# A change to a kernel

A Trainium2 kernel in Tile for eight cores. Each change is traced through the code before it is run; then its result is given, and at the end why.

## The inputs

From the reference program:

~~~python
kernel_name = 'mk_xattn_ffn_d1_seqx_r4_4e5ba6'
~~~

The reference program's inputs, by name, type and shape, before any split over the cores:

~~~text
x: bfloat16 [8, 112, 256]
ctx_768: bfloat16 [8, 375, 192]
L0_xattn_Wq: bfloat16 [256, 256]
L0_xattn_bq: bfloat16 [256]
L0_xattn_Wk: bfloat16 [192, 256]
L0_xattn_bk: bfloat16 [256]
L0_xattn_Wv: bfloat16 [192, 256]
L0_xattn_bv: bfloat16 [256]
L0_xattn_Wo: bfloat16 [256, 256]
L0_xattn_bo: bfloat16 [256]
L0_ffn_W_exp: bfloat16 [256, 1024]
L0_ffn_b_exp: bfloat16 [1024]
L0_ffn_up_weights: bfloat16 [10, 512, 2, 2]
L0_ffn_up_bias: bfloat16 [1024]
L0_ffn_down_weights: bfloat16 [10, 512, 2, 2]
L0_ffn_W_con: bfloat16 [1024, 256]
L0_ffn_b_con: bfloat16 [256]
L0_ffn_down_bias: bfloat16 [256]
~~~

## The kernel

This version passes the check below.

~~~python
import numpy as np
import ml_dtypes
import concourse.bass as bass
from concourse import masks, mybir
BF = mybir.dt.bfloat16
F32 = mybir.dt.float32
ALU = mybir.AluOpType
ACTF = mybir.ActivationFunctionType
T, D, S, CK, H, DH = 112, 256, 375, 192, 16, 16
KP, NCH = 125, 3
I32 = mybir.dt.int32
ET = mybir.EngineType
LENG = [ET.PE, ET.Activation, ET.DVE]
ENGS = {ET.PE, ET.Activation, ET.DVE, ET.Pool, ET.SP}
ALLC = ("core_a", "core_b", "hbm")
def input_shard_spec():
    return {
        "x": (ALLC, None, None),
        "ctx_768": (ALLC, None, None),
        "L0_ffn_W_exp": (None, ALLC),
        "L0_ffn_b_exp": (ALLC,),
        "L0_ffn_up_bias": (ALLC,),
    }
def _block_consts():
    c = np.zeros((128, 7 * 128 + 127), np.float32)
    b, r = np.arange(128)[:, None] // 64, np.arange(128)[:, None] % 64
    i = np.arange(128)[None, :]
    for s in range(7):
        c[:, 128 * s : 128 * s + 128] = ((i >> (s + 1)) == (r >> s)) & (((i >> s) & 1) == b)
        n = 1 << s
        c[:, 896 + n - 1 : 896 + 2 * n - 1] = (r % n) == np.arange(n)[None, :]
    return c.astype(ml_dtypes.bfloat16)
def _sel_consts():
    c = np.zeros((8, 24, 4, 28), np.float32)
    for core in range(8):
        k0, k1, k2 = core & 1, (core >> 1) & 1, core >> 2
        for i0 in range(2):
            c[core, 8 + 2 * k1 + k0, 2 * k2 + i0, i0] = 1
            c[core, 12 + 2 * k2 + k1, 2 * i0 + k0, 14 + i0] = 1
            for i1 in range(2):
                c[core, 4 + 2 * i0 + k0, 2 * k1 + i1, 2 + 2 * i1 + i0] = 1
                c[core, 12 + 4 + 2 * k2 + i0, 2 * i1 + k1, 14 + 2 + 2 * i1 + i0] = 1
                for i2 in range(2):
                    c[core, 2 * i0 + i1, 2 * k0 + i2, 6 + 4 * i2 + 2 * i1 + i0] = 1
                    c[core, 12 + 8 + 2 * i1 + i0, 2 * i2 + k2, 14 + 6 + 4 * i2 + 2 * i1 + i0] = 1
    return c.reshape(8 * 24, 112).astype(ml_dtypes.bfloat16)
SAFE = 72.0
PIECES = ((0, 16), (16, 48), (48, 80), (80, 112))
QUARTER = float(0x3E800000)
def kernel(tc, ins, outs):
    nc = tc.nc
    out = outs[0]
    V, A, G, PE, SP = nc.vector, nc.scalar, nc.gpsimd, nc.tensor, nc.sync
    consts = _block_consts()
    ctab = nc.inline_tensor(np.ascontiguousarray(consts[:, 0:896]), name="ctab")
    dtab = nc.inline_tensor(np.ascontiguousarray(consts[:, 896:]), name="dtab")
    stab = nc.inline_tensor(_sel_consts(), name="stab")
    with (
        tc.sbuf_pool(name="sb", bufs=1) as sb,
        tc.psum_pool(name="ps", bufs=2) as psS,
        tc.psum_pool(name="po", bufs=1) as psO,
        tc.psum_pool(name="pm", bufs=2) as psM,
        tc.psum_pool(name="pf", bufs=1) as psF,
    ):
        def pm(shape, dt=F32):
            return psM.tile(shape, dt, name="pm")
        def pf(shape, dt=F32):
            return psF.tile(shape, dt, name="pf")
        def psc_tile(p=128):
            return psS.tile([p, 2, 512], F32, name="psc")
        def st(shape, dt, name):
            return sb.tile(shape, dt, name=name)
        x_sb = st([T + 1, D], BF, "x_sb")
        ctx_sb = st([KP, NCH, CK], BF, "ctx_sb")
        cst = st([128, 896], BF, "cst")
        dlt = st([128, 127], BF, "dlt")
        sel = st([24, 112], BF, "sel")
        wq = st([128, 2, D], BF, "wq")
        wk = st([96, 2, D], BF, "wk")
        wv = st([96, 2, D], BF, "wv")
        wo4 = st([128, 4, D], BF, "wo4")
        ones = st([KP, 32], BF, "ones")
        bcol = [st([128, 2], BF, f"bcol{i}") for i in range(2)]
        b32 = [st([128, 2], F32, f"b32{i}") for i in range(2)]
        bvb = st([KP, D], BF, "bvb")
        bxb = st([T, 2, D], BF, "bxb")
        bcd = st([T, D], F32, "bcd")
        x1c = st([T, D], F32, "x1c")
        wex = st([128, 2, 128], BF, "wex")
        wexT = st([128, 257], BF, "wexT")
        wco = st([128, 8, D], BF, "wco")
        upb = st([128, 1], BF, "upb")
        upf = st([128, 1], F32, "upf")
        ubc = st([128, 1], F32, "ubc")
        ubj = st([128, 8], F32, "ubj")
        callr = st([128, 8], F32, "callr")
        w789r = st([24, 512], BF, "w789r")
        wrow = st([14, 256], BF, "wrow")
        idt = st([128, 128], BF, "idt")
        hmask = st([128, 4], BF, "hmask")
        vaug = st([KP, NCH, H, 32], BF, "vaug")
        zer = st([128, 512], BF, "zer")
        dummy = st([1, 2], F32, "dummy")
        epst = st([T, 1], F32, "epst")
        hm8 = st([128, 8], BF, "hm8")
        hmf = st([128, 4], F32, "hmf")
        qs0 = st([128, T], BF, "qs0")
        qs1 = st([128, T], BF, "qs1")
        absb = st([128, 2], BF, "absb")
        kmax = [st([128, 1], F32, f"kmax{i}") for i in range(2)]
        qmax = [st([128, 1], BF, f"qmax{i}") for i in range(2)]
        absk = st([128, 1], F32, "absk")
        hmb = st([128, 8], BF, "hmb")
        hk = [st([128, 8], BF, f"hk{i}") for i in range(2)]
        bmax = [st([KP, 1], F32, f"bmax{i}") for i in range(2)]
        shf = st([KP, 1], F32, "shf")
        scl = st([1, 2], I32, "scl")
        sreg = [A.alloc_register(f"sreg{i}") for i in range(2)]
        idb = st([T + 1, T], BF, "idb")
        flag = st([1, 1], I32, "flag")
        ident = idt[:]
        ws = (ins["L0_ffn_up_weights"], ins["L0_ffn_down_weights"])
        g_s = st([128, 257], BF, "g_s")
        g_r = st([128, 8, 257], BF, "g_r")
        u_s = st([128, 257], BF, "u_s")
        u_r = st([128, 8, 257], BF, "u_r")
        d_s = st([128, D], BF, "d_s")
        d_r = st([128, 8, D], BF, "d_r")
        y_s = st([T, D], BF, "y_s")
        y_r = st([T, 8, D], BF, "y_r")
        kT = [st([128, KP * NCH], BF, f"kT{i}") for i in range(2)]
        qb = st([128, 2, 4, T], BF, "qb")
        ctxT = st([96, 2, KP * NCH], BF, "ctxT")
        xnT = st([128, 2, T], BF, "xnT")
        lden = [st([128, 2, T], F32, f"lden{i}") for i in range(2)]
        rden = [st([128, 2, T], F32, f"rden{i}") for i in range(2)]
        attnT = st([128, 4, T], BF, "attnT")
        xn2T = st([128, 2, T], BF, "xn2T")
        gT = st([128, 8, T], BF, "gT")
        def col(i):
            return ins[i].rearrange("(k p) -> p k", k=2)
        def lnorm(src, name, after_stats=None):
            sta = st([T, 6], F32, name + "st")
            mv = st([T, 2], F32, name + "mv")
            sd = st([T, 1], F32, name + "sd")
            rs = st([T, 1], F32, name + "rs")
            o = st([T, D], BF, name + "o")
            V.bn_stats(out=sta[:], in_=src)
            V.bn_aggr(out=mv[:], in_=sta[:])
            A.activation(sd[:], mv[:, 1:2], ACTF.Ln, bias=epst[:])
            A.activation(rs[:], sd[:], ACTF.Exp, scale=-0.5)
            if after_stats:
                after_stats()
            V.tensor_scalar(out=o[:], in0=src, scalar1=mv[:, 0:1], scalar2=rs[:], op0=ALU.subtract, op1=ALU.mult)
            return o
        cctx = tc.collective(
            replica_groups=[list(range(8))],
            shared_outs=[g_r[:], u_r[:], d_r[:], y_r[:]],
            sems=3 + len(PIECES),
        )
        with tc.manual_schedule(engines=ENGS), cctx as cc:
            def rowb(n, p):
                return ins[n].rearrange("(o n) -> o n", o=1).to_broadcast([p, D])
            V.memset(zer[:], 0.0)
            V.memset(wo4[:], 0.0)
            A.dma_start(out=x_sb[0:T], in_=ins["x"][0])
            SP.dma_start(out=ctx_sb[:], in_=ins["ctx_768"][0].rearrange("(p c) d -> p c d", c=NCH))
            A.dma_start(out=wk[:], in_=ins["L0_xattn_Wk"].rearrange("(k p) n -> p k n", k=2))
            A.dma_start(out=wq[:], in_=ins["L0_xattn_Wq"].rearrange("(k p) n -> p k n", k=2))
            masks.make_identity(nc, idt[:])
            G.dma_start(out=bcol[1][:], in_=col("L0_xattn_bk"))
            G.dma_start(out=bcol[0][:], in_=col("L0_xattn_bq"))
            G.memset(idb[96 : T + 1], 1.0)
            G.tensor_copy(idb[0:T], ident[0:T, 0:T])
            pid = SP.partition_id()
            for m in range(2):
                SP.dma_start(out=wrow[7 * m : 7 * m + 7, :], in_=ws[m][0:7, bass.ds(pid * 64, 64)].rearrange("s r a b -> s (r a b)"))
            SP.dma_start(out=dlt[:], in_=dtab[:, :])
            SP.dma_start(out=cst[:], in_=ctab[:, :])
            SP.dma_start(out=wv[:], in_=ins["L0_xattn_Wv"].rearrange("(k p) n -> p k n", k=2))
            for m in range(2):
                SP.dma_start(out=w789r[12 * m : 12 * m + 12, :], in_=ws[m][7:10].rearrange("s (q p) a b -> (s q) (p a b)", q=4))
            SP.dma_start(out=sel[:], in_=stab[bass.ds(pid * 24, 24), :])
            SP.dma_start(out=bvb[:], in_=rowb("L0_xattn_bv", KP))
            SP.dma_start(out=wex[:], in_=ins["L0_ffn_W_exp"].rearrange("(k p) n -> p k n", k=2))
            SP.dma_start(out=wexT[:, 256:257], in_=ins["L0_ffn_b_exp"].rearrange("(p o) -> p o", o=1))
            SP.dma_start(out=wco[:], in_=ins["L0_ffn_W_con"].rearrange("(g p) c -> p g c", g=8))
            for j in range(4):
                SP.dma_start(
                    out=wo4[32 * j : 32 * j + 16],
                    in_=ins["L0_xattn_Wo"].rearrange("(g j d) n -> j d g n", g=4, j=4)[j],
                )
            SP.dma_start(out=x_sb[T : T + 1], in_=ins["L0_xattn_bo"].rearrange("(o n) -> o n", o=1))
            SP.dma_start(out=upb[:], in_=ins["L0_ffn_up_bias"].rearrange("(p o) -> p o", o=1))
            for i, n in enumerate(("L0_ffn_b_con", "L0_ffn_down_bias")):
                SP.dma_start(out=bxb[:, i], in_=rowb(n, T))
            V.memset(dummy[:], 1.0)
            V.memset(vaug[:, :, :, 16:32], 0.0)
            V.memset(ones[:], 1.0)
            V.memset(epst[:], 1e-5)
            def fill(n, out, w=64):
                for i in range(n):
                    PE.matmul(out[:, w * (i % 4) : w * (i % 4) + w], zer[:, 0 : out.shape[0]], zer[:, 0:w], start=True, stop=True)
            A.add_instruction(mybir.InstLoadActFuncSet(name=nc.get_next_instruction_name(), engine=ET.Activation, act_func_set_id=6))
            V.tensor_reduce(out=hmask[:], in_=idt[:].rearrange("p (s h e) -> p h s e", s=2, h=4), axis=mybir.AxisListType.XY, op=ALU.max)
            V.tensor_reduce(out=hm8[:], in_=idt[:].rearrange("p (h e) -> p h e", e=16), axis=mybir.AxisListType.X, op=ALU.max)
            V.tensor_single_scalar(out=hm8[:], in_=hm8[:], scalar=-0.25, op=ALU.mult)
            def ctx_t():
                pcs = [pm([96, NCH, 128], BF), pf([96, NCH, 128], BF)]
                for k in range(2):
                    for c in range(NCH):
                        PE.transpose(pcs[k][:, c, 0:KP], ctx_sb[:, c, 96 * k : 96 * k + 96], ident[:KP, :KP])
                ctv = ctxT[:].rearrange("p k (c n) -> p k c n", c=NCH)
                return ctv, pcs
            def kproj(g, pk, k):
                PE.matmul(pk, wk[:, k, 128 * g : 128 * g + 128], ctxT[:, k], start=(k == 0), stop=(k == 1))
            def kevac(g, pk):
                V.tensor_scalar(out=kT[g][:], in0=pk, scalar1=b32[1][:, g : g + 1], scalar2=None, op0=ALU.add)
            def qproj(g, pq):
                for k in range(2):
                    PE.matmul(pq, wq[:, k, 128 * g : 128 * g + 128], xnT[:, k], start=(k == 0), stop=(k == 1))
            def qmask0():
                for h in (2, 3):
                    A.activation(qb[:, 0, h], qs0[:], ACTF.Identity, scale=hmf[:, h : h + 1])
                G.tensor_tensor(out=qb[:, 0, 1], in0=qs0[:], in1=hmask[:, 1:2].to_broadcast([128, T]), op=ALU.mult)
                V.tensor_scalar(out=qb[:, 0, 0], in0=qs0[:], scalar1=hmf[:, 0:1], scalar2=None, op0=ALU.mult)
            def kbound(i):
                V.tensor_reduce(out=kmax[i][:], in_=kT[0][:] if i == 0 else pk1, axis=mybir.AxisListType.X, op=ALU.max, apply_absolute_value=True)
            def khead(i):
                if i == 1:
                    V.scalar_tensor_tensor(out=hk[1][:], in0=hm8[:], scalar=kmax[1][:], in1=hmb[:], op0=ALU.mult, op1=ALU.add)
                    return
                V.tensor_scalar(out=hk[i][:], in0=hm8[:], scalar1=kmax[i][:], scalar2=None, op0=ALU.mult)
            def qbound(g, pq):
                V.tensor_reduce(out=qmax[g][:], in_=pq[:], axis=mybir.AxisListType.X, op=ALU.max, apply_absolute_value=True)
            def bound(g, pb):
                PE.matmul(pb, qmax[g][:].to_broadcast([128, KP]), hk[g][:], start=True, stop=False)
                PE.matmul(pb, absb[:, g : g + 1].to_broadcast([128, KP]), hk[g][:], start=False, stop=True)
            def least(i, pb):
                V.tensor_reduce(out=bmax[i][:], in_=pb, axis=mybir.AxisListType.X, op=ALU.min)
            def shift():
                V.tensor_scalar(out=shf[:], in0=bmax[0][:], scalar1=SAFE, scalar2=0.0, op0=ALU.add, op1=ALU.min)
            def scale(i):
                V.tensor_scalar(out=scl[:, i : i + 1], in0=bmax[i][0:1, :], scalar1=-SAFE, scalar2=QUARTER, op0=ALU.is_ge, op1=ALU.mult)
            def vproj(c, pv):
                for k in range(2):
                    PE.matmul(pv, ctxT[:, k, KP * c : KP * c + KP], wv[:, k], start=(k == 0), stop=(k == 1))
            def vevac(c, n, pv):
                V.tensor_tensor(
                    out=vaug[:, c : c + n, :, 0:16],
                    in0=pv.rearrange("p c (h d) -> p c h d", h=H),
                    in1=bvb[:].rearrange("p (h d) -> p h d", h=H).unsqueeze(1).to_broadcast([KP, n, H, DH]),
                    op=ALU.add,
                )
            pe, ps = {}, {}
            def scores(g, c):
                psc = psc_tile(KP)
                for q in range(2):
                    PE.matmul(
                        psc[:, q, 0:448],
                        kT[g][64 * q : 64 * q + 64, KP * c : KP * c + KP],
                        qb[64 * q : 64 * q + 64, g],
                        start=True,
                        stop=True,
                    )
                ps[g, c] = psc
            def exps(g, c):
                psc = ps[g, c]
                pexp = st([KP, 8, T], BF, f"pexp{g}{c}")
                src, dst = psc[:, :, 0:448], pexp[:].rearrange("p (q h) t -> p q (h t)", q=2)
                if g == 0 and c == 0:
                    A.activation(dst, src, ACTF.Exp, bias=shf[:], scale=0.25)
                else:
                    A.activation(dst, src, ACTF.Exp, scale=sreg[g])
                pe[g, c] = pexp
            def pvmm(g, c, po):
                for q in range(2):
                    for j in range(4):
                        PE.matmul(
                            po[32 * j : 32 * j + 32, 0, q],
                            vaug[:, c, 8 * g + 4 * q + j],
                            pe[g, c][:, 4 * q + j],
                            start=(c == 0 and q == 0),
                            stop=False,
                        )
                for j in range(4):
                    PE.matmul(
                        po[32 * j : 32 * j + 32, 1],
                        ones[:],
                        pe[g, c][:].rearrange("p (q j) t -> p j q t", q=2)[:, j],
                        start=False,
                        stop=(c == 2),
                    )
            def log_den(g):
                A.activation(lden[g][:], po[g][:, 1], ACTF.Ln)
            def inv_den(g):
                A.activation(rden[g][:], lden[g][:], ACTF.Exp, scale=-1.0)
            def norm(g):
                V.tensor_tensor(out=attnT[:, 2 * g : 2 * g + 2], in0=po[g][:, 0], in1=rden[g][:], op=ALU.mult)
            wsel = st([128, 2, 2, 7], BF, "wsel")
            wexp = st([128, 508], BF, "wexp")
            c78 = st([128, 2, 2, 2], F32, "c78")
            call = st([128, 2, 2, 4], F32, "call")
            c7s = st([128, 2, 14], F32, "c7s")
            dc = st([128, 2, 8, 128], BF, "dc")
            ta = st([128, 2, 64], F32, "ta")
            tb = st([128, 2, 64], F32, "tb")
            mfull = st([128, 2, 128], BF, "mfull")
            mdT = st([128, 128], BF, "mdT")
            def pick():
                pw = pf([128, 2, 14])
                for a in range(2):
                    for b in range(2):
                        PE.matmul(
                            pw[64 * b : 64 * b + 64, a],
                            wrow[:].rearrange("s (r e) -> s r e", e=4)[:, :, 2 * a + b],
                            idt[0:14, 0:14],
                            start=(a == 0),
                            stop=(a == 1),
                        )
                V.tensor_copy(wsel[:].rearrange("p a m s -> p a (m s)"), pw[:])
            def expand(lo, hi):
                for s in range(lo, hi):
                    n = 1 << s
                    G.tensor_tensor(
                        out=wexp[:, 4 * n - 4 : 8 * n - 4].rearrange("p (m a q) -> p m a q", m=2, a=2),
                        in0=wsel[:, :, :, s].rearrange("p a m -> p m a").unsqueeze(3).to_broadcast([128, 2, 2, n]),
                        in1=dlt[:, n - 1 : 2 * n - 1].unsqueeze(1).unsqueeze(1).to_broadcast([128, 2, 2, n]),
                        op=ALU.mult,
                    )
            def compose_mm():
                pfs = pf([128, 508])
                for s in range(7):
                    n = 1 << s
                    seg = slice(4 * n - 4, 8 * n - 4)
                    PE.matmul(pfs[:, seg], cst[:, 128 * s : 128 * s + 128], wexp[:, seg], start=(s == 0), stop=(s == 6))
                return pfs
            def compose(pfs, between):
                V.tensor_copy(ta[:, :, 0:2], pfs[:, 0:4].rearrange("p (m a) -> p m a", m=2))
                cur, nxt = ta, tb
                for s in range(1, 6):
                    if s in between:
                        between[s]()
                    n = 1 << s
                    V.tensor_tensor(
                        out=nxt[:, :, 0 : 2 * n].rearrange("p m (a q) -> p m a q", a=2),
                        in0=cur[:, :, 0:n].unsqueeze(2).to_broadcast([128, 2, 2, n]),
                        in1=pfs[:, 4 * n - 4 : 8 * n - 4].rearrange("p (m a q) -> p m a q", m=2, a=2),
                        op=ALU.mult,
                    )
                    cur, nxt = nxt, cur
                return cur
            def compose_last(pfs, cur, m):
                V.tensor_tensor(
                    out=mfull[:, m].rearrange("p (a q) -> p a q", a=2),
                    in0=cur[:, m].unsqueeze(1).to_broadcast([128, 2, 64]),
                    in1=pfs[:, 252:508].rearrange("p (m a q) -> p m a q", m=2, a=2)[:, m],
                    op=ALU.mult,
                )
            def cross_mm():
                pcs = pf([128, 28])
                for e in range(4):
                    PE.matmul(pcs[:], w789r[:].rearrange("r (p e) -> r p e", e=4)[:, :, e], sel[:, 28 * e : 28 * e + 28], start=(e == 0), stop=(e == 3))
                return pcs
            def cross_evac(pcs):
                V.tensor_copy(c7s[:], pcs[:].rearrange("p (m v) -> p m v", m=2))
            def cross():
                G.tensor_tensor(
                    out=c78[:],
                    in0=c7s[:, :, 2:6].rearrange("p m (a g) -> p m a g", a=2),
                    in1=c7s[:, :, 0:2].unsqueeze(2).to_broadcast([128, 2, 2, 2]),
                    op=ALU.mult,
                )
                G.tensor_tensor(
                    out=call[:],
                    in0=c7s[:, :, 6:14].rearrange("p m (a g) -> p m a g", a=2),
                    in1=c78[:].rearrange("p m a g -> p m (a g)").unsqueeze(2).to_broadcast([128, 2, 2, 4]),
                    op=ALU.mult,
                )
            def diags():
                G.tensor_tensor(
                    out=dc[:, 0],
                    in0=ident.unsqueeze(1).to_broadcast([128, 8, 128]),
                    in1=call[:].rearrange("p m a g -> p m (a g)")[:, 0].unsqueeze(2).to_broadcast([128, 8, 128]),
                    op=ALU.mult,
                )
            def down(lo, hi):
                for g in range(lo, hi):
                    V.tensor_scalar(out=dc[:, 1, g], in0=mdT[:], scalar1=call[:].rearrange("p m a g -> p m (a g)")[:, 1, g : g + 1], scalar2=None, op0=ALU.mult)
            def wex_t0():
                pw = pm([128, 2, 128], BF)
                for k in range(2):
                    PE.transpose(pw[:, k], wex[:, k], ident)
                return pw
            def wex_t1(pw):
                V.tensor_copy(wexT[:, 0:256].rearrange("p (k n) -> p k n", k=2), pw[:])
            def gmap():
                pg = pm([128, 257])
                PE.matmul(pg[:], mfull[:, 0], wexT[:], start=True, stop=True)
                return pg
            def ei(b):
                return 4 * (b & 1) + 2 * ((b >> 1) & 1) + (b >> 2)
            psc0, psc1 = psc_tile(), psc_tile()
            fill(10, psc0[:, 0], 128)
            fill(20, psc0[:, 0])
            ctv, pcs = ctx_t()
            fill(6, psc0[:, 1])
            G.tensor_copy(hmf[:], hmask[:])
            G.tensor_copy(b32[1][:], bcol[1][:])
            G.tensor_copy(b32[0][:], bcol[0][:])
            xn = lnorm(x_sb[0:T], "ln1", lambda: [V.tensor_copy(ctv[:, k], pcs[k][:, :, 0:KP]) for k in range(2)])
            pk = pm([128, KP * NCH])
            px = pm([128, 2, T], BF)
            kproj(0, pk[:], 0)
            kproj(0, pk[:], 1)
            for k in range(2):
                PE.transpose(px[:, k], xn[:, 128 * k : 128 * k + 128], ident[:T, :T])
            V.tensor_copy(xnT[:], px[:])
            A.activation(kT[0][:], pk[:], ACTF.Identity, bias=b32[1][:, 0:1])
            pk1 = psc1[:, 0, 0 : KP * NCH]
            pq = [psc1[:, 1, 0:T], pm([128, T])]
            pick()
            V.scalar_tensor_tensor(out=absk[:], in0=b32[1][:, 1:2], scalar=-1.0, in1=b32[1][:, 1:2], op0=ALU.mult, op1=ALU.max)
            V.tensor_scalar(out=hmb[:], in0=hm8[:], scalar1=absk[:], scalar2=None, op0=ALU.mult)
            fill(6, psc0[:, 1])
            expand(0, 3)
            qproj(0, pq[0])
            fill(20, psc0[:, 1])
            kbound(0)
            V.scalar_tensor_tensor(out=absb[:], in0=b32[0][:], scalar=-1.0, in1=b32[0][:], op0=ALU.mult, op1=ALU.max)
            A.activation(qs0[:], pq[0], ACTF.Identity, bias=b32[0][:, 0:1])
            khead(0)
            qbound(0, qs0)
            qmask0()
            expand(3, 7)
            kproj(1, pk1, 0)
            kproj(1, pk1, 1)
            qproj(1, pq[1][:])
            kbound(1)
            A.activation(qs1[:], pq[1][:], ACTF.Identity, bias=b32[0][:, 1:2])
            A.activation(kT[1][:], pk1, ACTF.Identity, bias=b32[1][:, 1:2])
            fill(8, psc0[:, 1])
            pb0 = pm([KP, 8])
            bound(0, pb0[:])
            pb = psO.tile([KP, 2, D], F32, name="po")
            least(0, pb0[:])
            shift()
            scale(0)
            scores(0, 0)
            px7 = cross_mm()
            exps(0, 0)
            A.reg_load(sreg[0], scl[:, 0:1])
            vproj(0, pb[:, 0])
            scores(0, 1)
            exps(0, 1)
            cross_evac(px7)
            qbound(1, qs1)
            khead(1)
            vevac(0, 1, pb[:, 0:1])
            G.tensor_tensor(out=qb[:, 1], in0=qs1[:].unsqueeze(1).to_broadcast([128, 4, T]), in1=hmask[:].unsqueeze(2).to_broadcast([128, 4, T]), op=ALU.mult)
            cross()
            diags()
            pfs = compose_mm()
            pw = wex_t0()
            pb2 = pm([KP, 8])
            bound(1, pb2[:])
            scores(0, 2)
            exps(0, 2)
            vproj(1, pb[:, 1])
            pv2 = pm([KP, D])
            def unsafe_flag():
                V.tensor_scalar(out=flag[:], in0=bmax[0][0:1, :], scalar1=bmax[1][0:1, :], scalar2=-SAFE, op0=ALU.min, op1=ALU.is_lt)
            cur = compose(pfs, {2: lambda: least(1, pb2[:]), 3: lambda: scale(1), 4: unsafe_flag, 5: lambda: wex_t1(pw)})
            A.reg_load(sreg[1], scl[:, 1:2])
            vproj(2, pv2[:])
            scores(1, 0)
            exps(1, 0)
            compose_last(pfs, cur, 0)
            compose_last(pfs, cur, 1)
            vevac(1, 1, pb[:, 1:2])
            unsafe = nc.values_load(flag[0:1, 0:1], engines=LENG, min_val=0, max_val=1)
            scores(1, 1)
            exps(1, 1)
            pg = gmap()
            po = [psO.tile([128, 2, 2, T], F32, name="po"), pm([128, 2, 2, T])]
            pmt = pf([128, 128], BF)
            PE.transpose(pmt[:], mfull[:, 1], ident)
            V.tensor_copy(g_s[:], pg[:])
            V.tensor_copy(mdT[:], pmt[:])
            vevac(2, 1, pv2[:].unsqueeze(1))
            n = cc.remote_dma_broadcast_einops(g_r[:], g_s[:], remote_sem=cc.sems[0], repeat="R p f -> S p R f")
            scores(1, 2)
            exps(1, 2)
            pvmm(0, 0, po[0])
            pvmm(0, 1, po[0])
            pvmm(0, 2, po[0])
            pvmm(1, 0, po[1])
            with tc.If(unsafe > 0):
                sc = st([T, S], F32, "sc")
                mx = st([T, 1], F32, "mx")
                pr = st([T, S], BF, "pr")
                for h in range(H):
                    q, j = h // 4 % 2, h % 4
                    ps1 = psS.tile([T, S], F32, name="psc")[:]
                    PE.matmul(ps1, qb[64 * q : 64 * q + 64, h // 8, j], kT[h // 8][64 * q : 64 * q + 64], start=True, stop=True)
                    V.tensor_scalar(out=sc[:], in0=ps1, scalar1=0.25, scalar2=1e4, op0=ALU.mult, op1=ALU.min)
                    V.tensor_single_scalar(out=sc[:], in_=sc[:], scalar=-1e4, op=ALU.max)
                    V.tensor_reduce(out=mx[:], in_=sc[:], axis=mybir.AxisListType.X, op=ALU.max)
                    V.tensor_scalar(out=sc[:], in0=sc[:], scalar1=mx[:], scalar2=None, op0=ALU.subtract)
                    A.activation(pr[:], sc[:], ACTF.Exp)
                    pt1 = psS.tile([KP, NCH, 128], BF, name="psc")
                    for c in range(NCH):
                        PE.transpose(pt1[:, c, 0:T], pr[:, KP * c : KP * c + KP], ident[:T, :T])
                    for c in range(NCH):
                        V.tensor_copy(pe[h // 8, c][:, h % 8], pt1[:, c, 0:T])
                for c in range(NCH):
                    pvmm(0, c, po[0])
                pvmm(1, 0, po[1])
            pvmm(1, 1, po[1])
            down(0, 8)
            G.tensor_copy(upf[:], upb[:])
            G.tensor_copy(
                callr[:].rearrange("p (z y x) -> p z y x", z=2, y=2),
                call[:].rearrange("p m a g -> p m (a g)")[:, 0].rearrange("p (x y z) -> p z y x", x=2, y=2),
            )
            G.tensor_tensor(out=bcd[:], in0=bxb[:, 0], in1=bxb[:, 1], op=ALU.add)
            pvmm(1, 2, po[1])
            log_den(0)
            log_den(1)
            inv_den(0)
            inv_den(1)
            pX = psc_tile()[:, 0, 0:D]
            def xmm(lo, hi):
                for g in range(lo, hi):
                    PE.matmul(pX, dc[:, 1, g], wco[:, g], start=(g == 0), stop=(g == 7))
            px1 = pm([T, D])[:]
            PE.matmul(px1, idb[:], x_sb[:], start=True, stop=False)
            pus = pf([128, 256])
            cc.wait_inc(cc.sems[0], n, acquire=[g_r[:]])
            def usum(k):
                for r in range(8):
                    PE.matmul(pus[:, 128 * k : 128 * k + 128], g_r[:, r, 128 * k : 128 * k + 128], dc[:, 0, ei(r)], start=(r == 0 and k == 0), stop=(r == 7 and k == 1))
            V.tensor_tensor_reduce(
                out=ubj[:],
                in0=g_r[:, :, 256],
                in1=callr[:],
                scale=1.0,
                scalar=upf[:],
                op0=ALU.mult,
                op1=ALU.add,
                accum_out=ubc[:],
            )
            V.tensor_copy(u_s[:, 256:257], ubc[:])
            norm(0)
            norm(1)
            usum(0)
            usum(1)
            A.copy(u_s[:, 0:256], pus[:])
            n1 = cc.remote_dma_broadcast_einops(u_r[:], u_s[:], remote_sem=cc.sems[1], repeat="R p f -> S p R f")
            xmm(0, 1)
            for b in range(4):
                PE.matmul(px1, attnT[:, b], wo4[:, b], start=False, stop=(b == 3))
            xmm(1, 8)
            sta = st([T, 6], F32, "ln2st")
            mv = st([T, 2], F32, "ln2mv")
            sd = st([T, 1], F32, "ln2sd")
            rs = st([T, 1], F32, "ln2rs")
            xc = st([T, D], BF, "ln2xc")
            dg = st([T, T], BF, "ln2dg")
            V.bn_stats(out=sta[:], in_=px1)
            V.bn_aggr(out=mv[:], in_=sta[:])
            A.activation(sd[:], mv[:, 1:2], ACTF.Ln, bias=epst[:])
            A.copy(d_s[:], pX)
            A.activation(rs[:], sd[:], ACTF.Exp, scale=-0.5)
            V.tensor_scalar(out=xc[:], in0=px1, scalar1=mv[:, 0:1], scalar2=None, op0=ALU.subtract)
            V.tensor_scalar(out=dg[:], in0=ident[0:T, 0:T], scalar1=rs[:], scalar2=None, op0=ALU.mult)
            n3 = cc.remote_dma_broadcast_einops(d_r[:], d_s[:], remote_sem=cc.sems[2], repeat="R p f -> S p R f")
            A.activation(dummy[:, 1:2], epst[0:1, :], ACTF.Gelu)
            px2 = pm([128, 2, T])
            for k in range(2):
                PE.matmul(px2[:, k], xc[:, 128 * k : 128 * k + 128], dg[:], start=(k == 0), stop=(k == 1))
            V.tensor_copy(xn2T[:], px2[:])
            V.tensor_tensor(out=x1c[:], in0=px1, in1=bcd[:], op=ALU.add)
            cc.wait_inc(cc.sems[1], n1, acquire=[u_r[:]])
            cc.wait_inc(cc.sems[2], n3, acquire=[d_r[:]])
            chunks = ((0, 3, psc_tile()[:, 0]), (3, 6, psc_tile()[:, 0]), (6, 8, pf([128, 2 * T])))
            def hbias(lo, hi, ph):
                PE.matmul(ph[:, 0 : T * (hi - lo)], ident, u_r[:, lo:hi, 256:257].to_broadcast([128, hi - lo, T]), start=True, stop=False)
            hbias(*chunks[0])
            hbias(*chunks[1])
            py = psO.tile([T, 512], F32, name="po")
            for i, (lo, hi, ph) in enumerate(chunks):
                if i == 2:
                    hbias(lo, hi, ph)
                for g in range(lo, hi):
                    for k in range(2):
                        PE.matmul(ph[:, T * (g - lo) : T * (g - lo) + T], u_r[:, g, 128 * k : 128 * k + 128], xn2T[:, k], start=False, stop=(g == hi - 1 and k == 1))
                A.activation(gT[:, lo:hi].rearrange("p g t -> p (g t)"), ph[:, 0 : T * (hi - lo)], ACTF.Gelu)
            py = py[:, 0:D]
            for g in range(8):
                PE.matmul(py, gT[:, g], d_r[:, g], start=(g == 0), stop=(g == 7))
            V.tensor_tensor(out=y_s[:], in0=py, in1=x1c[:], op=ALU.add)
            ns = [cc.remote_dma_broadcast_einops(y_r[a:b], y_s[a:b], remote_sem=cc.sems[3 + i], repeat="R p f -> S p R f") for i, (a, b) in enumerate(PIECES)]
            for i, (a, b) in enumerate(PIECES):
                cc.wait_inc(cc.sems[3 + i], ns[i], acquire=[y_r[a:b]])
                SP.dma_start(out=out[:, a:b].rearrange("r p f -> p r f"), in_=y_r[a:b])
~~~

## The check

Each version is built for the chip and then run in the instruction-level simulator with its race detector on. The run must end, and the outputs must be finite and agree with the reference within bounds. A version can fail by a data race, a semaphore race, a deadlock, NaN or inf, wrong values, a read of memory that it has not written, or a refusal by the build. The simulator fills memory that was never written with NaN and refuses most reads of bytes that still belong to an earlier tile. Tile gives a tile its slot at its first write; tiles of one tag take their slots in the order in which the code first writes them, while other ready work may be reordered; a deadlock over slots is found when the kernel is built.

## Change 1, to the kernel above

~~~diff
--- before.py
+++ after.py
@@ -328,37 +328,31 @@
                         in1=dlt[:, n - 1 : 2 * n - 1].unsqueeze(1).unsqueeze(1).to_broadcast([128, 2, 2, n]),
                         op=ALU.mult,
                     )
-            def compose_mm():
-                pfs = pf([128, 508])
-                for s in range(7):
+            def compose_mm(pfs, lo, hi):
+                for s in range(lo, hi):
                     n = 1 << s
                     seg = slice(4 * n - 4, 8 * n - 4)
-                    PE.matmul(pfs[:, seg], cst[:, 128 * s : 128 * s + 128], wexp[:, seg], start=(s == 0), stop=(s == 6))
-                return pfs
-            def compose(pfs, between):
-                V.tensor_copy(ta[:, :, 0:2], pfs[:, 0:4].rearrange("p (m a) -> p m a", m=2))
-                cur, nxt = ta, tb
-                for s in range(1, 6):
-                    if s in between:
-                        between[s]()
-                    n = 1 << s
-                    V.tensor_tensor(
-                        out=nxt[:, :, 0 : 2 * n].rearrange("p m (a q) -> p m a q", a=2),
-                        in0=cur[:, :, 0:n].unsqueeze(2).to_broadcast([128, 2, 2, n]),
-                        in1=pfs[:, 4 * n - 4 : 8 * n - 4].rearrange("p (m a q) -> p m a q", m=2, a=2),
-                        op=ALU.mult,
-                    )
-                    cur, nxt = nxt, cur
-                return cur
-            def compose_last(pfs, cur, m):
+                    PE.matmul(pfs[:, seg], cst[:, 128 * s : 128 * s + 128], wexp[:, seg], start=True, stop=True)
+            def compose(pfs, s):
+                n, cur, nxt = 1 << s, (tb, ta)[s % 2], (ta, tb)[s % 2]
+                if s == 0:
+                    V.tensor_copy(nxt[:, :, 0:2], pfs[:, 0:4].rearrange("p (m a) -> p m a", m=2))
+                    return
+                V.tensor_tensor(
+                    out=nxt[:, :, 0 : 2 * n].rearrange("p m (a q) -> p m a q", a=2),
+                    in0=cur[:, :, 0:n].unsqueeze(2).to_broadcast([128, 2, 2, n]),
+                    in1=pfs[:, 4 * n - 4 : 8 * n - 4].rearrange("p (m a q) -> p m a q", m=2, a=2),
+                    op=ALU.mult,
+                )
+            def compose_last(pfs, m):
                 V.tensor_tensor(
                     out=mfull[:, m].rearrange("p (a q) -> p a q", a=2),
-                    in0=cur[:, m].unsqueeze(1).to_broadcast([128, 2, 64]),
+                    in0=tb[:, m].unsqueeze(1).to_broadcast([128, 2, 64]),
                     in1=pfs[:, 252:508].rearrange("p (m a q) -> p m a q", m=2, a=2)[:, m],
                     op=ALU.mult,
                 )
             def cross_mm():
-                pcs = pf([128, 28])
+                pcs = pm([128, 28])
                 for e in range(4):
                     PE.matmul(pcs[:], w789r[:].rearrange("r (p e) -> r p e", e=4)[:, :, e], sel[:, 28 * e : 28 * e + 28], start=(e == 0), stop=(e == 3))
                 return pcs
@@ -448,47 +442,58 @@
             scale(0)
             scores(0, 0)
             px7 = cross_mm()
+            pfs = pf([128, 508])
+            compose_mm(pfs, 0, 6)
             exps(0, 0)
             A.reg_load(sreg[0], scl[:, 0:1])
             vproj(0, pb[:, 0])
             scores(0, 1)
             exps(0, 1)
+            G.tensor_tensor(out=qb[:, 1], in0=qs1[:].unsqueeze(1).to_broadcast([128, 4, T]), in1=hmask[:].unsqueeze(2).to_broadcast([128, 4, T]), op=ALU.mult)
+            compose(pfs, 0)
             cross_evac(px7)
+            compose(pfs, 1)
             qbound(1, qs1)
+            compose(pfs, 2)
             khead(1)
+            compose(pfs, 3)
             vevac(0, 1, pb[:, 0:1])
-            G.tensor_tensor(out=qb[:, 1], in0=qs1[:].unsqueeze(1).to_broadcast([128, 4, T]), in1=hmask[:].unsqueeze(2).to_broadcast([128, 4, T]), op=ALU.mult)
+            compose(pfs, 4)
             cross()
             diags()
-            pfs = compose_mm()
+            compose_mm(pfs, 6, 7)
             pw = wex_t0()
             pb2 = pm([KP, 8])
             bound(1, pb2[:])
             scores(0, 2)
             exps(0, 2)
             vproj(1, pb[:, 1])
-            pv2 = pm([KP, D])
             def unsafe_flag():
                 V.tensor_scalar(out=flag[:], in0=bmax[0][0:1, :], scalar1=bmax[1][0:1, :], scalar2=-SAFE, op0=ALU.min, op1=ALU.is_lt)
-            cur = compose(pfs, {2: lambda: least(1, pb2[:]), 3: lambda: scale(1), 4: unsafe_flag, 5: lambda: wex_t1(pw)})
+            least(1, pb2[:])
+            compose(pfs, 5)
+            scale(1)
+            unsafe_flag()
+            wex_t1(pw)
             A.reg_load(sreg[1], scl[:, 1:2])
-            vproj(2, pv2[:])
+            compose_last(pfs, 0)
             scores(1, 0)
             exps(1, 0)
-            compose_last(pfs, cur, 0)
-            compose_last(pfs, cur, 1)
+            pv2 = pm([KP, D])
+            pg = gmap()
+            vproj(2, pv2[:])
+            compose_last(pfs, 1)
             vevac(1, 1, pb[:, 1:2])
-            unsafe = nc.values_load(flag[0:1, 0:1], engines=LENG, min_val=0, max_val=1)
+            V.tensor_copy(g_s[:], pg[:])
+            n = cc.remote_dma_broadcast_einops(g_r[:], g_s[:], remote_sem=cc.sems[0], repeat="R p f -> S p R f")
             scores(1, 1)
             exps(1, 1)
-            pg = gmap()
-            po = [psO.tile([128, 2, 2, T], F32, name="po"), pm([128, 2, 2, T])]
+            unsafe = nc.values_load(flag[0:1, 0:1], engines=LENG, min_val=0, max_val=1)
             pmt = pf([128, 128], BF)
             PE.transpose(pmt[:], mfull[:, 1], ident)
-            V.tensor_copy(g_s[:], pg[:])
+            po = [psO.tile([128, 2, 2, T], F32, name="po"), pm([128, 2, 2, T])]
             V.tensor_copy(mdT[:], pmt[:])
             vevac(2, 1, pv2[:].unsqueeze(1))
-            n = cc.remote_dma_broadcast_einops(g_r[:], g_s[:], remote_sem=cc.sems[0], repeat="R p f -> S p R f")
             scores(1, 2)
             exps(1, 2)
             pvmm(0, 0, po[0])
~~~

### Trace

1. The hunks in order.
 - `compose_mm` takes `pfs, lo, hi`, and each segment's matmul now has `start=True, stop=True`.
 - `compose` becomes one step per call and picks `ta`/`tb` by parity. `compose_last` reads `tb` and loses `cur`.
 - `cross_mm` takes its tile from tag `pm` instead of `pf`.
 - The body allocates `pfs` after `cross_mm`, runs segments 0 to 5 early, spreads compose steps 0 to 4 among the Vector work, and issues segment 6 later.
 - The Pool product into `qb[:, 1]` moves up.
 - `least`, step 5, `scale(1)`, `unsafe_flag` and `wex_t1` become straight-line. `compose_last(pfs, 0)` moves before `scores(1, 0)`.
 - `gmap`, `vproj(2)`, the `g_s` copy and the broadcast on `cc.sems[0]` move up. `values_load` and the `po` list move down.

2. Parity of `ta`/`tb`. At s=0, `nxt = (ta, tb)[0]` is `ta`, and columns 0:2 are written. At s=1, `cur = (tb, ta)[1]` is `ta` and `nxt` is `tb`, columns 0:4. At s=2 `tb` goes to `ta`, 0:8; at s=3 `ta` to `tb`, 0:16; at s=4 `tb` to `ta`, 0:32; at s=5 `ta[0:32]` to `tb[0:64]`. `compose_last` reads `tb[:, m]`, all 64 columns. The old loop swapped five times from `ta`, which also ends in `tb`. The values agree.

3. Do the repeated `start=True` flags lose data? Segment s covers columns 4n-4 to 8n-4: 0:4, 4:12, 12:28, 28:60, 60:124, 124:252, 252:508. They are disjoint, each has a single matmul, and 508 fp32 make 2032 bytes, inside one bank. The Trainium skill's PSUM page states that `first_mm` clears bits over the bank but leaves data readable. Segment 6 therefore leaves 124:252 intact for step 5, and no later matmul adds to an earlier segment. Finite, unchanged sums follow.

4. Can PE write segment 6 while Vector reads the same bank? `compose_mm(pfs, 6, 7)` is traced after `compose(pfs, 4)` and before `compose(pfs, 5)`. Both touch one tile in one bank, and Tile serializes any same-bank pair of two engines within a tensor. So PE waits for step 4, and step 5 waits for PE. No bank conflict is left open there.

5. Is `wexp` complete? `expand(0, 3)` and `expand(3, 7)` on Pool are both traced before `kproj(1, pk1, 0)`, well before `compose_mm(pfs, 0, 6)`. Every segment's writer precedes its reader, and Tile sees the dependency from Pool to PE. `cst` comes from its DMA as before.

6. Tag `pf`, one slot. The sequence is `pcs[1]`, the `pw` of `pick`, `pfs`, `pmt`, `pus`, the third chunk. `pick`'s tile is last read by the `wsel` copy, traced before `pfs` is first written. `pfs` is last read in `compose_last(pfs, 1)`, which precedes `PE.transpose(pmt[:], ...)`. Had `px7` stayed in `pf`, `pfs` would have needed `cross_evac`, traced later; its move to `pm` removes that question.

7. Tag `pm`, two slots. First writes run `pcs[0]`, `pk`, `px`, `pq[1]`, `pb0`, `px7`, `pw`, `pb2`, `pg`, `pv2`, `po[1]`, `px1`, `px2`.
 - At `px7`, `pq[1]` has its last reader, the `qs1` activation, already traced, and `pb0` has `least(0, ...)`.
 - At `pw`, `px7` has been read by `cross_evac`, and `pb0` is finished.
 - At `pb2`, `pw` is still live, because `wex_t1` comes later. The other slot is free since `px7` is finished.
 - At `pg`, `least(1, ...)` and `wex_t1` are both traced, so both slots can come free. `pv2` takes the second.
 - `pv2` is named before `pg` but written after it; since both slots are free, neither order blocks.
 - At `po[1]`, the `g_s` copy and `vevac(2, ...)` precede.
 No tile waits on a reader behind its own writer.

8. Can PE and Vector wait in a circle? PE runs `scores(0,0)`, cross, segments 0–5, `vproj(0)`, `scores(0,1)`, segment 6, `wex_t0`, `bound(1)`, `scores(0,2)`, `vproj(1)`, `scores(1,0)`, `gmap`, `vproj(2)`, `scores(1,1)`. Vector runs step 0, `cross_evac`, steps 1–3 mixed with `qbound` and `khead`, `vevac(0)`, step 4, `down` much later, then `least(1)`, step 5, `wex_t1`, `compose_last(0)`, `compose_last(1)`, `vevac(1)`, the `g_s` copy. Segment 6 waits on step 4, whose `vevac(0)` predecessor needs only `vproj(0)`, earlier on PE. `gmap` needs `compose_last(0)` and `wex_t1`, which need only earlier PE work. All waits point backwards in trace order, so no cycle forms.

9. Tags `psc` and `po`. Scores keep their order, each third use following the matching `exps`. `pb`'s last read, `vevac(1, 1, pb[:, 1:2])`, is before `pvmm(0, 0, po[0])`. `vproj(1)` starts in `pb`'s bank after `vevac(0)`, so that clearing hits finished data.

10. Moved Pool product. It reads `qs1` (written by the earlier activation) and `hmask`; `qb[:, 1]` is first read in `scores(1, 0)`. All operands are SBUF, legal for Pool. `cross()` still follows `cross_evac`, and `diags()` follows `cross()`.

11. Moved `gmap`, broadcast and loads. `mfull[:, 0]` is written by `compose_last(pfs, 0)`, `wexT[:, 0:256]` by `wex_t1`, column 256 by its DMA. `g_s` is copied before the broadcast, and nothing rewrites it afterwards. `cc.sems[0]` still has one send and one wait on `n`. `scl[:, 1:2]` is written before the `sreg[1]` load, and `flag` before `values_load`, which still precedes `tc.If(unsafe > 0)`.

12. Operand rules. `cross_evac` reads PSUM on Vector; `compose` has one PSUM input. No `cur` remains in use, and every call matches its new signature.

13. Weighing. No fault was met. The riskiest access is step 5's read of `pfs[:, 124:252]` after segment 6 cleared the bank's bits; it closes with `start=True` clearing bits and not data, and Tile's same-bank ordering. The forecast is that the version passes.

Verdict before the run: it passes the check (chance of passing: 85 in 100).

### Result

The version passed the check.

## Why change 1 passed

A near version read memory that it had not written, or went out of bounds:

~~~text
concourse.bass_interp.WorkerFailure: Worker process crashed during simulation: 1 (exit code 1), 2 (exit code 1), 3 (exit code 1), 4 (exit code 1), 5 (exit code 1), 6 (exit code 1), 7 (exit code 1), 8 (exit code 1)
Worker 1 raised RuntimeError: Attempt to read data for sbuf tensor c7s_235 (id: 83) accessed memory that's uninitialized
(The other workers' errors are in this exception's `raised`, and on stderr.)
~~~

From that version to this one (the hunks that bear on the fault; 2 others are left out):

~~~diff
--- before.py
+++ after.py
@@ -455,4 +451,13 @@
             exps(0, 1)
             G.tensor_tensor(out=qb[:, 1], in0=qs1[:].unsqueeze(1).to_broadcast([128, 4, T]), in1=hmask[:].unsqueeze(2).to_broadcast([128, 4, T]), op=ALU.mult)
+            compose(pfs, 0)
+            cross_evac(px7)
+            compose(pfs, 1)
+            qbound(1, qs1)
+            compose(pfs, 2)
+            khead(1)
+            compose(pfs, 3)
+            vevac(0, 1, pb[:, 0:1])
+            compose(pfs, 4)
             cross()
             diags()
@@ -466,19 +471,11 @@
             def unsafe_flag():
                 V.tensor_scalar(out=flag[:], in0=bmax[0][0:1, :], scalar1=bmax[1][0:1, :], scalar2=-SAFE, op0=ALU.min, op1=ALU.is_lt)
-            cur = compose(
-                pfs,
-                {
-                    1: lambda: cross_evac(px7),
-                    2: lambda: qbound(1, qs1),
-                    3: lambda: khead(1),
-                    4: lambda: vevac(0, 1, pb[:, 0:1]),
-                    5: lambda: least(1, pb2[:]),
-                },
-            )
+            least(1, pb2[:])
+            compose(pfs, 5)
             scale(1)
             unsafe_flag()
             wex_t1(pw)
             A.reg_load(sreg[1], scl[:, 1:2])
-            compose_last(pfs, cur, 0)
+            compose_last(pfs, 0)
             scores(1, 0)
             exps(1, 0)
~~~

The easiest place to break is `c7s`, whose only writer is `cross_evac(px7)` and whose readers are the two Pool products in `cross()`. This change scatters Vector work between compose steps, and `cross_evac` moves with it. In the passing version `cross_evac(px7)` is written after `compose(pfs, 0)` and ahead of `cross()`, so Tile has a writer to make the Pool reads wait for.

The near version passed `1: lambda: cross_evac(px7)` into `compose(...)`, called after `cross()` and `diags()`. When `cross()` was traced, nothing had written `c7s`. The message says that a read of `c7s_235` "accessed memory that's uninitialized". It does not name the instruction; the first product, which writes `c78` from `c7s[:, :, 2:6]` and `c7s[:, :, 0:2]`, is the likely one.

The deciding rule comes from the check and the message: a read of unwritten bytes such as this one of `c7s`, by a Pool product, is refused. That a later-traced write cannot serve an earlier-traced read follows from Tile building its dependencies as instructions are traced.

The split bank also holds. Segments of `pfs` are disjoint and each has one matmul, so `start=True` for segment 6 clears bits of the bank but not the data in 124:252, as the Trainium skill's PSUM page states. The pass was in the simulator; a chip was not run.

The trace in hindsight. The forecast was right. Step 10 holds the deciding fact, "`cross()` still follows `cross_evac`", though in one line; step 13 ranked the `pfs` bank as riskiest, while the near run broke at `c7s`. Step 8 is false in "`down` much later, then `least(1)`": the code writes `least(1, pb2[:])` first, and `down(0, 8)` comes only after `pvmm(1, 1, po[1])`. Its conclusion stands, since `least(1)` needs only `bound(1)`, earlier on PE. Step 1 is false where it lists `vproj(2)` among what moves up: `vproj(2, pv2[:])` stood ahead of `scores(1, 0)` and now comes after `exps(1, 0)` and `gmap()`, so it moves down; step 8 lists it in its right place. Step 12's "No `cur` remains in use" holds only for the body, since `compose` keeps a local `cur`. The pass settles the absence of a slot deadlock in step 7, which is found when the kernel is built, and for the simulator the absence of a circle in step 8 and the intact data of segments 0 to 5 in step 3.

To carry over. When work handed to a helper as callbacks is interleaved with other code, find for each buffer where its writer is actually called, and check that this call is traced ahead of every reader, on other engines too.
